# A change to a kernel

A Trainium2 kernel in raw Bass. Each change is traced through the code before it is run; then its result is given, and at the end why.

## The inputs

From the reference program:

~~~python
kernel_name = 'mk_gnn_resnorm_d4_gnn_r32_14f152'
~~~

The reference program's inputs, by name, type and shape:

~~~text
x: float32 [3125, 96]
src: int32 [103125]
dst: int32 [103125]
edge_attr_96: float32 [103125, 96]
L0_gnn_W_self: float32 [96, 96]
L0_gnn_W_neigh: float32 [96, 96]
L0_gnn_b: float32 [96]
L1_gnn_Wq: float32 [96, 96]
L1_gnn_bq: float32 [96]
L1_gnn_Wk: float32 [96, 96]
L1_gnn_bk: float32 [96]
L1_gnn_We: float32 [96, 96]
L1_gnn_be: float32 [96]
L1_gnn_Wv: float32 [96, 96]
L1_gnn_bv: float32 [96]
L2_gnn_weight: float32 [96, 96]
L2_gnn_bias: float32 [96]
L3_gnn_W_lin: float32 [96, 96]
L3_gnn_b_lin: float32 [96]
L3_gnn_W_root: float32 [96, 96]
L3_gnn_b_root: float32 [96]
~~~

## The kernel

This version passes the check below. Parts that the changes do not touch are left out, as marked.

~~~python
import concourse.bass as bass
from concourse import mybir
from contextlib import ExitStack
def residual_gnn_kernel(nc, x_in, src_in, dst_in, ea_in, w_self, w_neigh, w_kvq, w_edge, w_gcn, w_lin_root, out, n_nodes, n_edges):
    fp32, bf16, i32 = mybir.dt.float32, mybir.dt.bfloat16, mybir.dt.int32
    fp16, u8 = mybir.dt.float16, mybir.dt.uint8
    ALU, ACT, AX = mybir.AluOpType, mybir.ActivationFunctionType, mybir.AxisListType.X
    P = 128
    D = 96
    H = 8
    HD = D // H
    NB = x_in.shape[0] // P
    NR = NB * P
    NT = src_in.shape[1]
    G = 5
    CG = 6
    CT = G * CG
    C = NT // CT
    HT = CT // 2
    KV_RING = 3
    USED0 = KV_RING + 1
    QSCALE = float(HD) ** -0.5
    PAD_DST = 1 << 20
    LAST_BASE = NR - P
    PASSES_MAX = (n_nodes - 1) // P + 1
    NH = (n_nodes + P - 1) // P
    SW = 16
    BT = 3
    BC = NT // BT
    KEYS = NH * SW
    ACT_H = 15
    ctx = ExitStack()
    with ctx:
        def sb(name, shape, dt=fp32):
            return ctx.enter_context(nc.sbuf_tensor(name, shape, dt))
        def pb(name, shape, dt=fp32):
            return ctx.enter_context(nc.psum_tensor(name, shape, dt))
        def sem(name):
            return ctx.enter_context(nc.semaphore(name))
        kv_tab = nc.dram_tensor("kv_tab", [NR, 2 * D], fp32, kind="Internal").ap()
        q_tab = nc.dram_tensor("q_tab", [NR, 3 * D], bf16, kind="Internal").ap()
        t2_tab = nc.dram_tensor("t2_tab", [NR, D], fp32, kind="Internal").ap()
        t3_tab = nc.dram_tensor("t3_tab", [NR, D], fp32, kind="Internal").ap()
        WA = D + 1
        WT = D + H
        sums = {0: nc.dram_tensor("sum0", [NR, WA], fp32, kind="Internal").ap(),
                1: nc.dram_tensor("sum1", [NR, WT], fp32, kind="Internal").ap(),
                2: nc.dram_tensor("sum2", [NR, WA], fp32, kind="Internal").ap(),
                3: nc.dram_tensor("sum3", [NR, WA], fp32, kind="Internal").ap()}
        tables = {0: x_in, 2: t2_tab, 3: t3_tab}
        def rows(ap):
            return ap.rearrange("(b p) d -> p b d", p=P)
        ident = sb("ident", [P, P])
        ident_b = sb("ident_b", [P, P], bf16)
        iota_i = sb("iota_i", [P, P], i32)
        iota_f = sb("iota_f", [P, P])
        key_i = sb("key_i", [P, KEYS], i32)
        iota_h = sb("iota_h", [P, KEYS], fp16)
        ones = sb("ones", [P, P])
        iota_6 = sb("iota_6", [P, P, 2 * BT], bf16)
        lo_h = sb("lo_h", [P, NT], bf16)
        zero_b = sb("zero_b", [P, P], bf16)
        first_f = sb("first_f", [1, BC])
        first_i = sb("first_i", [1, BC + 2], i32)
        degsum = sb("degsum", [P, 1])
        bad_f = sb("bad_f", [1, 1])
        bad_i = sb("bad_i", [1, 1], i32)
        outpart = sb("outpart", [P, NH])
        src_all = sb("src_all", [P, NT], i32)
        dst_all = sb("dst_all", [P, NT], i32)
        dst_f = sb("dst_f", [P, NT])
        slot0 = sb("slot0", [P, NT])
        slot = sb("slot", [P, NT])
        key = slot
        cmin = sb("cmin", [P, 2 * C])
        cred = sb("cred", [C, 2])
        cwide = sb("cwide", [C, 2, P])
        base0 = sb("base0", [P, C])
        base_f = sb("base_f", [1, C])
        base_i = sb("base_i", [1, C + 1], i32)
        span_f = sb("span_f", [1, C])
        span_m = sb("span_m", [1, 1])
        span_i = sb("span_i", [1, 1], i32)
        xa = sb("xa", [P, NB, D])
        ya = sb("ya", [P, NB, D])
        agg = sb("agg", [P, NB, WT])
# ... lines 87 to 92 left out
        parts = sb("parts", [P, NB, 3 * D + 2], bf16)
        MID, LOW, HIGH, ONE = 0, D, 2 * D, 3 * D
        counts = sb("counts", [P, NH, NH * P], u8)
        area = sb("area", [P, NB * 3 * D])
        kvq = area[:, :].rearrange("p (b d) -> p b d", d=3 * D)
        at = 0
        def carve(n):
            nonlocal at
            at += n
            return area[:, at - n:at]
        kv = carve(KV_RING * G * 2 * D).rearrange("p (r g d) -> p r g d", r=KV_RING, g=G)
        oh = carve(2 * G * P).rearrange("p (u g n) -> p u g n", u=2, g=G)
        ea = carve(KV_RING * G * P).rearrange("p (r n) -> p r n", r=KV_RING)
        prod = carve(2 * G * D).rearrange("p (u n) -> p u n", u=2)
        r3 = area[:, (KV_RING * 2 * D + 2 * P) * G:][:, 0:NB * D].rearrange("p (b d) -> p b d", d=D)
        block_b = area[:, 0:NH * P].bitcast(bf16).rearrange("p (u h n) -> p u h n", u=2, h=NH)
        BR = 4
        key_oh = area[:, 0:BR * BT * KEYS // 2].bitcast(bf16).rearrange("p (u t n) -> p u t n", u=BR, t=BT)
        lo_oh = area[:, BR * BT * KEYS // 2:][:, 0:2 * BT * P].bitcast(bf16).rearrange("p (u n t) -> p u n t", u=2, n=P)
        w_self_t = sb("w_self_t", [D + 1, D])
        w_neigh_t = sb("w_neigh_t", [D, D])
        w_kvq_t = sb("w_kvq_t", [D + 1, 3 * D])
        w_edge_t = sb("w_edge_t", [D + 1, D])
        w_gcn_t = sb("w_gcn_t", [D + 1, D])
        w_lr_t = sb("w_lr_t", [D + 1, 2 * D])
        xs = sb("xs", [P, 2, 2 * D])
        xT = sb("xT", [D + 1, 2, 2 * P])
        idx = sb("idx", [P, 2, HT], i32)
        oh_b = sb("oh_b", [P, 2, G, P], bf16)
        ohT = sb("ohT", [P, 2, G, P], bf16)
        q_land = sb("q_land", [P, 3 * D], bf16)
        q_win = sb("q_win", [P, 3 * D], bf16)
        sc = sb("sc", [P, 2, G * H])
        msg = sb("msg", [P, 2, G, WT])
        flush = sb("flush", [P, WT])
        lo_f = sb("lo_f", [P, NT])
        oh_hi = sb("oh_hi", [P, 2, G, NB], bf16)
        bank = [pb(f"bank{i}", [P, 512]) for i in range(8)]
        E_ps = [bank[0], bank[1]]
        Q_ps = [bank[2], bank[3]]
        T_ps = [bank[4][:, :].bitcast(bf16), bank[5][:, :].bitcast(bf16)]
        acc = bank[6]
        N_t = [bank[0], bank[1]]
        N_o = [bank[2], bank[3]]
        s_in_x, s_in_e, s_in_w, s_zeroed = sem("in_x"), sem("in_e"), sem("in_w"), sem("zeroed")
        s_zeros = sem("zeros_ready")
        s_pool = sem("pool_step")
        s_ident = sem("ident_ready")
        s_identb = sem("identb_ready")
        s_prep = sem("prep_step")
        s_prep_pe = sem("prep_transposed")
        s_base = sem("bases_ready")
        s_deg_oh, s_deg_mm = sem("deg_onehot"), sem("deg_summed")
        b_clear, b_oh, b_mm, b_fix, b_wr = (sem("counts_clear"), sem("window_onehot"), sem("window_summed"),
                                            sem("window_joined"), sem("window_written"))
        d_go, d_cv, d_ca, d_mm, d_ea, d_st, d_ev = (sem("dense_parts"), sem("dense_block_dve"), sem("dense_block_act"),
                                              sem("dense_product"), sem("dense_high_part"), sem("dense_mid_part"), sem("dense_evicted"))
        s_degsum, s_total, s_bad = sem("degree_sums"), sem("total"), sem("bad_known")
        s_outdeg = sem("outdeg_step")
        d_parts = sem("dense_dve_step")
        deg_step = sem("outdeg_dve_step")
        s_tab2, s_tab3 = sem("t2_stored"), sem("t3_stored")
        block = ctx.enter_context(nc.Block())
        class Agg:
            def __init__(self, k):
                n = f"L{k}_"
                self.idx_ready = [sem(n + f"idx_ready{i}") for i in range(2)]
                self.gathered = [sem(n + f"gathered{i}") for i in range(KV_RING)]
                self.used = sem(n + "used")
                self.oh_ready = sem(n + "onehot")
                self.chunk_summed = sem(n + "chunk_summed")
                self.flush_ready = sem(n + "flush_ready")
                self.flushed = sem(n + "flushed")
                self.pass_ready = sem(n + "pass_ready")
                self.go = sem(n + "table_ready")
                self.step = sem(n + "dve_step")
        L = {k: Agg(k) for k in range(4)}
        A = L[1]
# ... lines 171 to 183 left out
        def passes(eng):
            eng.wait_ge(s_base, 1)
            span = eng.value_load(span_i[0:1, 0:1], min_val=0, max_val=n_nodes - 1)
            return eng.snap(span // P + 1, min_val=1, max_val=PASSES_MAX)
        def load_bad(eng):
            eng.wait_ge(s_bad, 1)
            return eng.value_load(bad_i[0:1, 0:1], min_val=0, max_val=1)
        def load_firsts(eng, c):
            return nc.values_load_multi_w_load_instructions(first_i[0:1, bass.ds(c, BR)], engines=[eng.engine],
                                                            min_val=0, max_val=n_nodes)[1]
        def wait_alone(eng, s, value):
            eng.wait_ge(s, value)
            eng.sem_inc(s_waited, 1)
        @block.sync
        def _(sp):
            sp.dma_start(dst_all[:, :], dst_in).then_inc(s_in_e, 16)
            sp.dma_start(src_all[:, :], src_in).then_inc(s_in_e, 16)
            sp.dma_start(xa[:, :, :], rows(x_in)).then_inc(s_in_x, 16)
            for t, w in ((w_self_t, w_self), (w_neigh_t, w_neigh), (w_kvq_t, w_kvq), (w_edge_t, w_edge),
# ... lines 203 to 210 left out
            def load_idx(a, it, c, h):
                sp.wait_ge(a.used, it * CG + h * (CG // 2) + 1)
                sp.dma_start(idx[:, h, :], src_in[:, bass.ds(c * CT + h * HT, HT)]).then_inc(a.idx_ready[h], 16)
            def aggregate(k):
                a = L[k]
                with sp.Fori(0, npass) as p:
                    with sp.Fori(0, C) as c:
                        it = sp.snap(p * C + c)
                        for h in range(2):
                            load_idx(a, it, c, h)
            def attention():
                a = A
                sp.wait_ge(a.go, 2)
                with sp.Fori(0, npass) as p:
                    wait_alone(sp, a.pass_ready, p + 1)
                    with sp.Fori(0, C) as c:
# ... lines 227 to 229 left out
                        sp.wait_ge(a.qwin, it + 1)
                        sp.dma_start(q_land[:, :], q_tab[bass.ds(b, P), :]).then_inc(a.q_ready, 16)
                        for g in range(CG):
                            if g == CG // 2:
# ... lines 234 to 238 left out
            def load_sums(k, w):
                sp.wait_ge(sums_whole[k], 1)
                sp.dma_start(agg[:, :, 0:w], rows(sums[k])).then_inc(sums_loaded[k], 16)
# ... lines 242 to 272 left out
        def _(pool):
            nc.gpsimd.memset(ident[:, :], 0.0).then_inc(s_pool, 1)
            nc.gpsimd.iota(iota_i[:, :], [[1, P]], base=0, channel_multiplier=0).then_inc(s_pool, 1)
            nc.gpsimd.iota(key_i[:, :], [[1, KEYS]], base=0, channel_multiplier=0).then_inc(s_pool, 1)
            pool.wait_ge(s_pool, 1)
            nc.gpsimd.affine_select(out=ident[:, :], in_=ident[:, :], compare_op=ALU.not_equal, fill=1.0, base=0,
                                    pattern=[[-1, P]], channel_multiplier=1).then_inc(s_ident, 1)
            nc.gpsimd.memset(counts[:, :, :].rearrange("p h n -> p (h n)").bitcast(i32), 0).then_inc(b_clear, 1)
            npass = passes(pool)
            def add_window(a, k, w, b, n):
                pool.wait_ge(a.flush_ready, n + 1)
                pool.dma_start(sums[k][bass.ds(b, P), :], flush[:, 0:w], accum_op=ALU.add).then_inc(a.flushed, 16)
            def run(k, table, w_row, w_sum):
                a = L[k]
                pool.wait_ge(a.go, 2 if k else 1)
                with pool.Fori(0, npass) as p:
                    wait_alone(pool, a.pass_ready, p + 1)
                    with pool.Fori(0, C) as c:
                        it = pool.snap(p * C + c)
                        for g in range(CG):
# ... lines 293 to 296 left out
                            for j in range(G):
                                col = (g % (CG // 2)) * G + j
                                pool.indirect_dma_start(
                                    kv[:, g % KV_RING, j, 0:w_row], None, table,
                                    bass.IndirectOffsetOnAxis(ap=idx[:, h, col:col + 1], axis=0)
                                    ).then_inc(a.gathered[g % KV_RING], 16)
                            if g == 4:
                                b = pool.value_load(base_i[0:1, bass.ds(c, 1)], min_val=0, max_val=LAST_BASE)
                                add_window(a, k, w_sum, b, p * (C + 1) + c)
                    b = pool.value_load(base_i[0:1, C:C + 1], min_val=0, max_val=LAST_BASE)
                    add_window(a, k, w_sum, b, p * (C + 1) + C)
                pool.wait_ge(a.flushed, npass * (16 * (C + 1)))
                nc.gpsimd.sem_inc(sums_whole[k], 1)
            pool.wait_ge(s_zeroed, 64)
            bad = load_bad(pool)
            with pool.If(bad):
                run(0, x_in, D, WA)
            run(1, kv_tab, 2 * D, WT)
            with pool.If(bad):
                run(2, t2_tab, D, WA)
            with pool.If(bad):
                run(3, t3_tab, D, WA)
        @block.scalar
        def _(act):
            nc.scalar.preload_act_table(ACT.Sqrt)
            act.wait_ge(b_clear, 1)
            act.wait_ge(b_oh, 1)
            def write_window(c, u, first):
                    act.wait_ge(b_fix, c + 1)
                    nc.scalar.copy(counts[:, :, bass.ds(first, SW)],
                                   bank[u][:, 0:KEYS].rearrange("p (h n) -> p h n", n=SW)).then_inc(b_wr, 1)
            with act.Fori(0, BC // BR) as i:
                firsts = load_firsts(act, i * BR)
                for w in range(BR):
                    write_window(i * BR + w, w, firsts[w])
            firsts = load_firsts(act, BC // BR * BR)
            for w in range(BC % BR):
                write_window(BC // BR * BR + w, w, firsts[w])
            def dense(m):
                def convert(b, u):
                    act.wait_ge(d_mm, b + (m * NH + 1))
                    nc.scalar.copy(block_b[:, u, 0:ACT_H, :], counts[:, 0:ACT_H, bass.ds(b * P, P)]).then_inc(d_ca, 1)
                def evict(b, u):
                    act.wait_ge(d_mm, b + (m * NH + 3))
                    nc.scalar.copy(agg[:, bass.ds(b, 1), 0:WA].rearrange("p o d -> p (o d)"),
                                   N_o[u][:, HIGH:HIGH + WA]).then_inc(d_ea, 1)
                act.wait_ge(d_go, m + 1)
                convert(0, 0)
                with act.Fori(0, NH // 2) as i:
                    for u in range(2):
                        convert(i * 2 + (u + 1), 1 - u)
                        evict(i * 2 + u, u)
                evict(NH - 1, 0)
            npass = passes(act)
            def node(m, ins):
                act.wait_ge(n_go, m + 1)
                with act.Fori(0, NB // 2) as i:
                    for u in range(2):
                        n = i * 2 + (u + m * NB)
                        act.wait_ge(n_tr, n + 1)
                        for k, src in enumerate(ins):
                            last = nc.scalar.copy(xs[:, u, k * D:(k + 1) * D],
                                                  src[:, bass.ds(i * 2 + u, 1), 0:D].rearrange("p o d -> p (o d)"))
                        last.then_inc(n_staged, 1)
                    for u in range(2):
                        n = i * 2 + (u + m * NB)
# ... lines 363 to 367 left out
            def root(ap):
                roots[0] += 1
                act.wait_ge(s_sqrt_in, roots[0])
                nc.scalar.activation(ap, ap, ACT.Sqrt).then_inc(s_sqrt, 1)
# ... lines 372 to 409 left out
                act.nop()
            with act.Else():
                dense(2)
            root(stat[:, 2, :])
        @block.tensor
        def _(pe):
            pe.wait_ge(s_ident, 1)
            pe.wait_ge(s_prep, 4)
            for m in range(2):
                last = nc.tensor.transpose(bank[m][0:C, 0:P], cmin[:, m * C:(m + 1) * C], ident[:, :])
            last.then_inc(s_prep_pe, 1)
            pe.wait_ge(s_prep, 8)
            for m in range(2):
                last = nc.tensor.transpose(bank[2 + m][:, 0:C], cwide[:, m, :], ident[0:C, 0:C])
            last.then_inc(s_prep_pe, 1)
            pe.wait_ge(s_prep, 15)
            nc.tensor.matmul(bank[4][:, 0:BC], ones[0:1, :], first_f[0:1, :], start=True, stop=True).then_inc(s_prep_pe, 1)
            def window(c, w):
                    pe.wait_ge(b_oh, c + 1)
                    pe.wait_ge(b_wr, c + 1)
                    for t in range(BT):
                        last = nc.tensor.matmul(bank[w][:, 0:KEYS], lo_oh[:, w // 2, :, (w % 2) * BT + t], key_oh[:, w, t, :],
                                                start=(t == 0), stop=(t == BT - 1))
                    last.then_inc(b_mm, 1)
            with pe.Fori(0, BC // BR) as i:
                for w in range(BR):
                    window(i * BR + w, w)
            for w in range(BC % BR):
                window(BC // BR * BR + w, w)
            def dense(m):
                def product(b, u):
                    n = b + m * NH
                    pe.wait_ge(d_ca, n + 1)
                    pe.wait_ge(d_cv, n + 1)
                    pe.wait_ge(d_ev, n + 1)
                    for h in range(NH):
                        last = nc.tensor.matmul(N_o[u][:, 0:ONE + 1], block_b[:, u, h, :], parts[:, h, 0:ONE + 1],
                                                start=(h == 0), stop=(h == NH - 1))
                    last.then_inc(d_mm, 1)
                with pe.Fori(0, NH // 2) as i:
                    for u in range(2):
                        product(i * 2 + u, u)
                product(NH - 1, 0)
            def out_degrees():
                pe.wait_ge(s_deg_oh, 1)
                nc.tensor.matmul(bank[7][:, 0:NB], zero_b[:, :], zero_b[:, 0:NB], start=True, stop=False,
                                 skip_group_check=True)
                with pe.Fori(0, NT // (2 * G)) as i:
                    for u in range(2):
                        pe.wait_ge(s_deg_oh, i * 2 + u + 2)
                        for j in range(G):
                            last = nc.tensor.matmul(bank[7][:, 0:NB], oh_b[:, u, j, :], oh_hi[:, u, j, :],
                                                    start=False, stop=False, skip_group_check=True)
                        last.then_inc(s_deg_mm, 1)
            npass = passes(pe)
            def aggregate(k):
                a = L[k]
                with pe.Fori(0, npass) as p:
                    with pe.Fori(0, C) as c:
                        it = pe.snap(p * C + c)
                        pe.wait_ge(a.flush_ready, p * (C + 1) + c + 1)
                        for g in range(CG):
# ... lines 472 to 474 left out
                            for j in range(G):
                                last = nc.tensor.matmul(acc[:, 0:WA], oh[:, g % 2, j, :], kv[:, r, j, 0:WA],
                                                        start=(g == 0 and j == 0), stop=(g == CG - 1 and j == G - 1))
                            last.then_inc(a.used, 1)
            def node(m, widths, n_out):
                pe.wait_ge(n_go, m + 1)
                with pe.Fori(0, NB // 2) as i:
                    for u in range(2):
# ... lines 483 to 485 left out
                        for k in range(len(widths)):
                            last = nc.tensor.transpose(N_t[u][0:D, k * P:(k + 1) * P], xs[:, u, k * D:(k + 1) * D],
                                                       ident[:, :])
                        last.then_inc(n_tr, 1)
                    for u in range(2):
                        n = i * 2 + (u + m * NB)
                        pe.wait_ge(n_xT, n + 3)
                        pe.wait_ge(n_ev, n + 1)
                        for k, (w, w_rows) in enumerate(widths):
                            last = nc.tensor.matmul(N_o[u][:, 0:n_out], xT[0:w_rows, u, k * P:(k + 1) * P], w[:, :],
                                                    start=(k == 0), stop=(k == len(widths) - 1))
                        last.then_inc(n_mm, 1)
            dense(0)
            pe.wait_ge(s_degsum, 1)
            nc.tensor.matmul(bank[4][0:1, 0:1], degsum[:, :], ones[:, 0:1], start=True, stop=True).then_inc(s_total, 1)
            bad = load_bad(pe)
            with pe.If(bad):
# ... lines 503 to 507 left out
            def segment(it, g):
                n = it * CG + g
                pe.wait_ge(a.used, n + USED0 + 1)
                pe.wait_ge(a.oh32, n + 3)
                for j in range(G):
                    last = nc.tensor.matmul(acc[:, 0:WT], oh[:, g % 2, j, :], msg[:, g % 2, j, :],
                                            start=(g == 0 and j == 0), stop=(g == CG - 1 and j == G - 1))
                last.then_inc(a.seg, 1)
            with pe.Fori(0, npass) as p:
                with pe.Fori(0, C) as c:
                    it = pe.snap(p * C + c)
                    for g in range(CG):
# ... lines 520 to 522 left out
                        for j in range(G):
                            last = nc.tensor.transpose(T_ps[u][:, j * P:(j + 1) * P], oh_b[:, u, j, :], ident_b[:, :])
                        last.then_inc(a.ohT_ps, 1)
                        pe.wait_ge(a.ea_ready[r], (it * 2 + g // KV_RING + 1) * 16)
                        pe.wait_ge(a.t1, n + 1)
                        for j in range(G):
                            last = nc.tensor.matmul(E_ps[u][:, j * D:(j + 1) * D], ea[0:D + 1, r, j * P:(j + 1) * P],
                                                    w_edge_t[:, :], start=True, stop=True)
                        last.then_inc(a.e_done, 1)
                        if g == 0:
                            pe.wait_ge(a.qwin, it + 2)
                        pe.wait_ge(a.ohT_sb, n + 3)
                        pe.wait_ge(a.t2, n + 1)
                        for j in range(G):
                            for part in range(3):
                                last = nc.tensor.matmul(Q_ps[u][:, j * D:(j + 1) * D], ohT[:, u, j, :],
                                                        q_win[:, part * D:(part + 1) * D],
                                                        start=(part == 0), stop=(part == 2))
                        last.then_inc(a.q_done, 1)
                        if g:
                            segment(it, g - 1)
# ... lines 544 to 558 left out
        @block.vector
        def _(dve):
            class Steps:
                def __init__(self, s, base=0):
                    self.s, self.n, self.base = s, 0, base
                def __call__(self, ins):
                    self.n += 1
                    ins.then_inc(self.s, 1)
                    dve.wait_ge(self.s, self.base + self.n)
            V = nc.vector
            V.memset(agg[:, :, :], 0.0).then_inc(s_zeros, 1)
            for s_ in (n_tr, n_xT, n_mm, n_ev):
                V.sem_inc(s_, 2)
            for k in range(4):
                V.sem_inc(L[k].used, USED0)
            V.sem_inc(A.e_done, KV_RING)
            V.sem_inc(A.qwin, 1)
            V.sem_inc(b_wr, BR)
            for s_ in (d_mm, d_ev):
                V.sem_inc(s_, 2)
            for s_ in (A.oh32, A.ohT_ps, A.ohT_sb, A.q_done, A.t1, A.t2, A.seg):
                V.sem_inc(s_, 2)
            prep = Steps(s_prep)
            dve.wait_ge(s_in_e, 32)
            prep(V.tensor_copy(dst_f[:, :], dst_all[:, :]))
            prep(V.tensor_reduce(cmin[:, 0:C], dst_f[:, :].rearrange("p (c t) -> p c t", t=CT), AX, ALU.min))
            prep(V.scalar_tensor_tensor(out=slot0[:, :], in0=dst_f[:, :], scalar=float(PAD_DST), in1=dst_f[:, :],
                                        op0=ALU.is_lt, op1=ALU.mult))
            prep(V.tensor_reduce(cmin[:, C:2 * C], slot0[:, :].rearrange("p (c t) -> p c t", t=CT), AX, ALU.max))
            dve.wait_ge(s_prep_pe, 1)
            prep(V.tensor_reduce(cred[:, 0:1], bank[0][0:C, 0:P], AX, ALU.min))
            prep(V.tensor_reduce(cred[:, 1:2], bank[1][0:C, 0:P], AX, ALU.max))
            for m in range(2):
                prep(V.tensor_copy(cwide[:, m, :], cred[:, m:m + 1].broadcast_to([C, P])))
            dve.wait_ge(s_prep_pe, 2)
            prep(V.tensor_copy(base0[:, :], bank[2][:, 0:C]))
            prep(V.tensor_tensor(span_f[:, :], bank[3][0:1, 0:C], base0[0:1, :], ALU.subtract))
            prep(V.tensor_reduce(span_m[:, :], span_f[:, :], AX, ALU.max))
            prep(V.tensor_tensor(slot0[:, :].rearrange("p (c t) -> p c t", t=CT),
                                 dst_f[:, :].rearrange("p (c t) -> p c t", t=CT),
                                 base0[:, :].unsqueeze(2).broadcast_to([P, C, CT]), ALU.subtract))
            prep(V.memset(base_i[:, :], 0))
            V.tensor_copy(span_i[:, :], span_m[:, :]).then_inc(s_base, 1)
            prep(V.memset(ones[:, :], 1.0))
            prep(V.tensor_scalar(first_f[:, :], dst_f[0:1, :].rearrange("p (c t) -> p c t", t=BT)[:, :, 0], float(n_nodes),
                                 None, ALU.min))
            dve.wait_ge(s_ident, 1)
            prep(V.tensor_copy(ident_b[:, :], ident[:, :]))
            prep(V.tensor_copy(iota_f[:, :], iota_i[:, :]))
            prep(V.tensor_copy(iota_h[:, :], key_i[:, :]))
            prep(V.memset(zero_b[:, :], 0.0))
            prep(V.memset(xT[D:D + 1, :, :], 1.0))
            prep(V.tensor_scalar(dst_all[:, :], src_all[:, :], P - 1, None, ALU.bitwise_and))
            prep(V.tensor_scalar(src_all[:, :], src_all[:, :], 7, None, ALU.logical_shift_right))
            prep(V.tensor_copy(lo_f[:, :], dst_all[:, :]))
            prep(V.tensor_copy(lo_h[:, :], dst_all[:, :]))
            prep(V.tensor_copy(iota_6[:, :, :], iota_f[:, :].unsqueeze(2).broadcast_to([P, P, 2 * BT])))
            dve.wait_ge(s_prep_pe, 3)
            prep(V.memset(first_i[:, :], 0))
            prep(V.tensor_copy(first_i[:, 0:BC], first_f[:, :]))
            prep(V.tensor_tensor(key[:, :].rearrange("p (c t) -> p c t", t=BT),
                                 dst_f[:, :].rearrange("p (c t) -> p c t", t=BT),
                                 bank[4][:, 0:BC].unsqueeze(2).broadcast_to([P, BC, BT]), ALU.subtract))
            prep(V.tensor_scalar(dst_f[:, :], key[:, :], float(SW), float(PAD_DST), ALU.is_ge, ALU.mult))
            prep(V.tensor_tensor(dst_f[:, :], dst_f[:, :], key[:, :], ALU.add))
            prep(V.tensor_scalar(key[:, :], key[:, :], 0.0, float(PAD_DST), ALU.is_lt, ALU.mult))
            prep(V.tensor_tensor(dst_f[:, :], dst_f[:, :], key[:, :], ALU.add))
            prep(V.scalar_tensor_tensor(out=key[:, :], in0=src_all[:, :], scalar=float(SW), in1=dst_f[:, :],
                                        op0=ALU.mult, op1=ALU.add))
            def onehot(dst, width, vals, at):
                return V.tensor_tensor(dst, iota_f[:, 0:width].unsqueeze(1).broadcast_to([P, G, width]),
                                       vals[:, bass.ds(at, G)].unsqueeze(2).broadcast_to([P, G, width]), ALU.is_equal)
            def low_onehots(c, u):
                V.tensor_tensor(lo_oh[:, u, :, :], iota_6[:, :, :],
                                lo_h[:, bass.ds(c * BT, 2 * BT)].unsqueeze(1).broadcast_to([P, P, 2 * BT]), ALU.is_equal)
            def window_onehots(c, u):
                for t in range(BT):
                    last = V.tensor_scalar(key_oh[:, u, t, :], iota_h[:, :], key[:, bass.ds(c * BT + t, 1)], None,
                                           ALU.is_equal)
                last.then_inc(b_oh, 1)
            def join(c, u, first):
                dve.wait_ge(b_mm, c + 1)
                dve.wait_ge(b_wr, c + BR)
                shared = bank[u][:, 0:KEYS].rearrange("p (h n) -> p h n", n=SW)[:, :, 0]
                V.tensor_tensor(shared, shared, counts[:, :, bass.ds(first, 1)].rearrange("p h o -> p (h o)"),
                                ALU.add).then_inc(b_fix, 1)
            dve.wait_ge(b_clear, 1)
            low_onehots(0, 0)
            window_onehots(0, 0)
            window_onehots(1, 1)
            with dve.Fori(0, BC // BR) as i:
                firsts = load_firsts(dve, i * BR)
                for w in range(BR):
                    if w % 2 == 0:
                        low_onehots(i * BR + (w + 2), (w // 2 + 1) % 2)
                    window_onehots(i * BR + (w + 2), (w + 2) % BR)
                    join(i * BR + w, w, firsts[w])
            firsts = load_firsts(dve, BC // BR * BR)
            join(BC - 2, 0, firsts[0])
            join(BC - 1, 1, firsts[1])
            dve.wait_ge(b_wr, BC + BR)
            def split(src, rest, st):
                st(V.tensor_copy(parts[:, :, HIGH:HIGH + D], src))
                st(V.tensor_tensor(rest, src, parts[:, :, HIGH:HIGH + D], ALU.subtract))
                st(V.tensor_copy(parts[:, :, MID:MID + D], rest))
                st(V.tensor_tensor(rest, rest, parts[:, :, MID:MID + D], ALU.subtract))
                st(V.tensor_copy(parts[:, :, LOW:LOW + D], rest))
            def dense(m, src, st):
                split(src, agg[:, :, 0:D], st)
                st(V.memset(agg[:, NH:NB, :], 0.0))
                st(V.memset(parts[:, :, ONE:ONE + 1], 1.0))
                V.sem_inc(d_go, 1)
                def convert(b, u):
                    dve.wait_ge(d_mm, b + (m * NH + 1))
                    V.tensor_copy(block_b[:, u, ACT_H:NH, :], counts[:, ACT_H:NH, bass.ds(b * P, P)]).then_inc(d_cv, 1)
                def evict(b, u):
                    n = b + m * NH
                    row = agg[:, bass.ds(b, 1), 0:D].rearrange("p o d -> p (o d)")
                    dve.wait_ge(d_mm, n + 3)
                    dve.wait_ge(d_ea, n + 1)
                    V.tensor_tensor(row, row, N_o[u][:, MID:MID + D], ALU.add).then_inc(d_st, 1)
                    dve.wait_ge(d_st, n + 1)
                    V.tensor_tensor(row, row, N_o[u][:, LOW:LOW + D], ALU.add).then_inc(d_ev, 1)
                convert(0, 0)
                with dve.Fori(0, NH // 2) as i:
                    for u in range(2):
                        convert(i * 2 + (u + 1), 1 - u)
                        evict(i * 2 + u, u)
                evict(NH - 1, 0)
                dve.wait_ge(d_ev, (m + 1) * NH + 2)
            def out_degrees():
                st = Steps(deg_step)
                st(V.tensor_scalar(slot[:, :], slot0[:, :], float(n_nodes), float(PAD_DST), ALU.is_ge, ALU.mult))
                st(V.tensor_tensor(slot[:, :], slot[:, :], src_all[:, :], ALU.add))
                V.sem_inc(s_deg_oh, 1)
                V.sem_inc(s_deg_mm, 2)
# ... lines 695 to 702 left out
            def start_pass_state(k):
                a = L[k]
                st = Steps(a.step)
                st(V.tensor_copy(slot[:, :], slot0[:, :]))
                st(V.tensor_copy(base_f[:, :], base0[0:1, :]))
                return st
            def open_pass(k, p):
                a = L[k]
                st = Steps(a.step, p * 4 + 3)
                st(V.tensor_scalar(base_i[0:1, 1:C + 1], base_f[:, :], float(LAST_BASE), None, ALU.min))
                st(V.memset(flush[:, :], 0.0))
                V.sem_inc(a.pass_ready, 1)
                V.sem_inc(a.flush_ready, 1)
            def close_pass(k, p):
                dve.wait_ge(L[k].flushed, (p + 1) * (16 * (C + 1)))
                st = Steps(L[k].step, p * 4 + 5)
                st(V.tensor_scalar(slot[:, :], slot[:, :], float(-P), None, ALU.add))
                st(V.tensor_scalar(base_f[:, :], base_f[:, :], float(P), None, ALU.add))
            def copy_window(a, p, c, n, w):
                dve.wait_ge(a.flushed, (p * (C + 1) + c + 1) * 16)
                V.tensor_copy(flush[:, 0:w], acc[:, 0:w]).then_inc(a.flush_ready, 1)
# ... lines 724 to 739 left out
            def root(ins):
                roots[0] += 1
                ins.then_inc(s_sqrt_in, 1)
                dve.wait_ge(s_sqrt, roots[0])
            def layer_norm(y, dst):
                wide = stat[:, 0, :].unsqueeze(2).broadcast_to([P, NB, D])
                st(V.tensor_reduce(stat[:, 0, :], y, AX, ALU.add))
                st(V.tensor_scalar(stat[:, 0, :], stat[:, 0, :], 1.0 / D, None, ALU.mult))
                st(V.tensor_tensor(y, y, wide, ALU.subtract))
                st(V.tensor_tensor(sq, y, y, ALU.mult))
                st(V.tensor_reduce(stat[:, 1, :], sq, AX, ALU.add))
                root(V.tensor_scalar(stat[:, 2, :], stat[:, 1, :], 1.0 / D, 1e-5, ALU.mult, ALU.add))
                st(V.reciprocal(stat[:, 3, :], stat[:, 2, :]))
                st(V.tensor_tensor(dst, y, stat[:, 3, :].unsqueeze(2).broadcast_to([P, NB, D]), ALU.mult))
            def node(m, n_out, evict):
                with dve.Fori(0, NB // 2) as i:
                    for u in range(2):
                        dve.wait_ge(n_mm, i * 2 + (u + m * NB + 3))
                        evict(i * 2 + u, N_o[u]).then_inc(n_ev, 1)
                dve.wait_ge(n_ev, (m + 1) * NB + 2)
            st = Steps(n_step)
            def blk(t, b, w=D):
                return t[:, bass.ds(b, 1), 0:w].rearrange("p o d -> p (o d)")
            def dense_or_edges(k, m):
                with dve.If(bad):
                    aggregate(k)
                    dve.wait_ge(sums_loaded[k], 16)
                with dve.Else():
                    dense(m, ya[:, :, :], Steps(d_parts, 7 * (m - 1)))
# ... lines 769 to 784 left out
            V.tensor_tensor(agg[:, :, 0:D], agg[:, :, 0:D], stat[:, 0, :].unsqueeze(2).broadcast_to([P, NB, D]),
                            ALU.mult).then_inc(n_go, 1)
            node(0, D, lambda b, ps: V.tensor_tensor(blk(ya, b), blk(xa, b), ps[:, 0:D], ALU.add))
            layer_norm(ya[:, :, :], xa[:, :, :])
# ... lines 789 to 799 left out
            def scores(it, g):
                u, r, n = g % 2, g % KV_RING, it * CG + g
                dve.wait_ge(a.e_done, n + KV_RING + 1)
                dve.wait_ge(a.gathered[r], (it * 2 + g // KV_RING + 1) * (16 * G))
                pr = prod[:, u, :].rearrange("p (g d) -> p g d", g=G)
                V.tensor_tensor(pr, kv[:, r, :, 0:D], E_ps[u][:, 0:G * D].rearrange("p (g d) -> p g d", g=G),
                                ALU.mult).then_inc(a.t1, 1)
            def reduce_scores(it, g):
                u, n = g % 2, it * CG + g
                dve.wait_ge(a.q_done, n + 3)
                dve.wait_ge(a.t1, n + 3)
                V.tensor_tensor(prod[:, u, :], prod[:, u, :], Q_ps[u][:, 0:G * D], ALU.mult).then_inc(a.t2, 1)
                dve.wait_ge(a.t2, n + 3)
                V.tensor_reduce(sc[:, u, :], prod[:, u, :].rearrange("p (s d) -> p s d", d=HD), AX,
                                ALU.add).then_inc(a.red, 1)
                dve.wait_ge(a.red, n + 1)
                V.tensor_scalar(sc[:, u, :], sc[:, u, :], -5.0, 5.0, ALU.max, ALU.min).then_inc(a.sc, 1)
            def messages(it, g):
                u, r, n = g % 2, g % KV_RING, it * CG + g
                dve.wait_ge(a.exp, n + 1)
                w = msg[:, u, :, D:WT].unsqueeze(3).broadcast_to([P, G, H, HD])
                V.tensor_tensor(msg[:, u, :, 0:D].rearrange("p g (h d) -> p g h d", h=H),
                                kv[:, r, :, D:2 * D].rearrange("p g (h d) -> p g h d", h=H), w,
                                ALU.mult).then_inc(a.used, 1)
            def slots(it, c, g):
                n = it * CG + g
                dve.wait_ge(a.ohT_ps, n + 1)
                dve.wait_ge(a.oh32, n + 1)
                onehot(oh_b[:, g % 2, :, :], P, slot, c * CT + g * G).then_inc(a.oh_ready, 1)
            PIECES = 3
            SLICE = -(-n_nodes // (C * PIECES))
            def out_degree_piece(p, c, k):
                V.tensor_reduce(outpart[:, :], counts[:, :, bass.ds(c * (PIECES * SLICE) + k * SLICE, SLICE)], AX,
                                ALU.add).then_inc(s_outdeg, 1)
                dve.wait_ge(s_outdeg, p * (2 * PIECES * C + 1) + c * (2 * PIECES) + (2 * k + 2))
                V.tensor_tensor(outdeg[:, 0:NH], outdeg[:, 0:NH], outpart[:, :], ALU.add).then_inc(s_outdeg, 1)
            with dve.Fori(0, npass) as p:
                open_pass(1, p)
# ... lines 838 to 864 left out
            V.tensor_tensor(ya[:, :, :], xa[:, :, :], dinv_out[:, :].unsqueeze(2).broadcast_to([P, NB, D]),
                            ALU.mult).then_inc(s_t2, 1)
            dve.wait_ge(s_t2, 1)
            dense_or_edges(2, 1)
            V.tensor_tensor(agg[:, :, 0:D], agg[:, :, 0:D], dinv_in[:, :].unsqueeze(2).broadcast_to([P, NB, D]),
                            ALU.mult).then_inc(n_go, 1)
            node(2, D, lambda b, ps: V.tensor_tensor(blk(ya, b), blk(xa, b), ps[:, 0:D], ALU.add))
            layer_norm(ya[:, :, :], xa[:, :, :])
            V.sem_inc(n_go, 1)
            def evict3(b, ps):
                V.tensor_copy(blk(r3, b), ps[:, D:2 * D])
                return V.tensor_copy(blk(ya, b), ps[:, 0:D])
            node(3, 2 * D, evict3)
            V.tensor_tensor(ya[:, :, :], ya[:, :, :], dinv_in[:, :].unsqueeze(2).broadcast_to([P, NB, D]),
                            ALU.mult).then_inc(s_t3, 1)
            dve.wait_ge(s_t3, 1)
            dense_or_edges(3, 2)
# ... lines 882 to 887 left out
def kernel(x, src, dst, edge_attr_96, L0_gnn_W_self, L0_gnn_W_neigh, L0_gnn_b, L1_gnn_Wq, L1_gnn_bq, L1_gnn_Wk, L1_gnn_bk,
# ... lines 889 to 894 left out
    P, NR, NT, E, N = 128, 26 * 128, 810, 103125, 3125
    A = np.asarray
    def edges(a, fill):
        padded = np.full((NT * P,), fill, np.int32)
        padded[:E] = A(a)
        return np.ascontiguousarray(padded.reshape(NT, P).T)
    def with_bias(w, b):
        return np.ascontiguousarray(np.concatenate([A(w), A(b)[None, :]], axis=0))
# ... lines 903 to 921 left out
    args = [nc.dram_tensor(n, list(a.shape), mb.dt.from_np(a.dtype), kind="ExternalInput").ap() for n, a in arrays.items()]
    out = nc.dram_tensor("out", [N, 96], mb.dt.float32, kind="ExternalOutput").ap()
# ... lines 924 to 927 left out
~~~

## The check

Each version is built for the chip and then run in the instruction-level simulator with its race detector on. The run must end, and the outputs must be finite and agree with the reference within bounds. A version can fail by a data race, a semaphore race, a deadlock, NaN or inf, wrong values, a read of memory that it has not written, or a refusal by the build. The simulator fills memory that was never written with NaN and refuses most reads of bytes that still belong to an earlier tile. The race detector takes semaphore waits and drains, with what follows from them, as order. Queue order serves between TensorE's matmuls and transposes, except in the row-tile case below; on another engine it does not order a compute instruction's write after an earlier compute instruction's read, whatever the distance. It also counts as data races, when nothing orders them, two engines on one PSUM bank and 32-partition quadrant, reads included; two matmuls from different row tiles of one tiling mode into one bank and quadrant; and two Pool instructions in which different Q7 cores both read or both write the same 16 partitions, the cores being counted from each operand's start partition. A wait on an engine's compute instruction covers its earlier compute instructions. Most reads of SBUF or PSUM bytes last written under another tensor's name are refused, padding included.

## Change 1, to the kernel above

~~~diff
--- before.py
+++ after.py
@@ -65,6 +65,9 @@
         degsum = sb("degsum", [P, 1])
         bad_f = sb("bad_f", [1, 1])
         bad_i = sb("bad_i", [1, 1], i32)
+        carry = sb("carry", [P, BC])
+        carry_h = sb("carry_h", [P, BC], bf16)
+        iota_c = sb("iota_c", [P, NH, 1], bf16)
         outpart = sb("outpart", [P, NH])
         src_all = sb("src_all", [P, NT], i32)
         dst_all = sb("dst_all", [P, NT], i32)
@@ -108,7 +111,8 @@
         block_b = area[:, 0:NH * P].bitcast(bf16).rearrange("p (u h n) -> p u h n", u=2, h=NH)
         BR = 4
         key_oh = area[:, 0:BR * BT * KEYS // 2].bitcast(bf16).rearrange("p (u t n) -> p u t n", u=BR, t=BT)
-        lo_oh = area[:, BR * BT * KEYS // 2:][:, 0:2 * BT * P].bitcast(bf16).rearrange("p (u n t) -> p u n t", u=2, n=P)
+        lo_oh = area[:, BR * BT * KEYS // 2:][:, 0:BR * BT * P].bitcast(bf16).rearrange("p (u n t) -> p u n t", u=BR, n=P)
+        carry_oh = area[:, BR * BT * (KEYS // 2 + P):][:, 0:NH * BC // 2].bitcast(bf16).rearrange("p (h c) -> p h c", h=NH)
         w_self_t = sb("w_self_t", [D + 1, D])
         w_neigh_t = sb("w_neigh_t", [D, D])
         w_kvq_t = sb("w_kvq_t", [D + 1, 3 * D])
@@ -143,8 +147,8 @@
         s_prep_pe = sem("prep_transposed")
         s_base = sem("bases_ready")
         s_deg_oh, s_deg_mm = sem("deg_onehot"), sem("deg_summed")
-        b_clear, b_oh, b_mm, b_fix, b_wr = (sem("counts_clear"), sem("window_onehot"), sem("window_summed"),
-                                            sem("window_joined"), sem("window_written"))
+        b_clear, b_oh, b_mm, b_wr = (sem("counts_clear"), sem("window_onehot"), sem("window_summed"),
+                                            sem("window_written"))
         d_go, d_cv, d_ca, d_mm, d_ea, d_st, d_ev = (sem("dense_parts"), sem("dense_block_dve"), sem("dense_block_act"),
                                               sem("dense_product"), sem("dense_high_part"), sem("dense_mid_part"), sem("dense_evicted"))
         s_degsum, s_total, s_bad = sem("degree_sums"), sem("total"), sem("bad_known")
@@ -322,7 +326,7 @@
             act.wait_ge(b_clear, 1)
             act.wait_ge(b_oh, 1)
             def write_window(c, u, first):
-                    act.wait_ge(b_fix, c + 1)
+                    act.wait_ge(b_mm, c + BR + 1)
                     nc.scalar.copy(counts[:, :, bass.ds(first, SW)],
                                    bank[u][:, 0:KEYS].rearrange("p (h n) -> p h n", n=SW)).then_inc(b_wr, 1)
             with act.Fori(0, BC // BR) as i:
@@ -425,17 +429,22 @@
             pe.wait_ge(s_prep, 15)
             nc.tensor.matmul(bank[4][:, 0:BC], ones[0:1, :], first_f[0:1, :], start=True, stop=True).then_inc(s_prep_pe, 1)
             def window(c, w):
-                    pe.wait_ge(b_oh, c + 1)
-                    pe.wait_ge(b_wr, c + 1)
-                    for t in range(BT):
-                        last = nc.tensor.matmul(bank[w][:, 0:KEYS], lo_oh[:, w // 2, :, (w % 2) * BT + t], key_oh[:, w, t, :],
-                                                start=(t == 0), stop=(t == BT - 1))
-                    last.then_inc(b_mm, 1)
-            with pe.Fori(0, BC // BR) as i:
-                for w in range(BR):
-                    window(i * BR + w, w)
-            for w in range(BC % BR):
-                window(BC // BR * BR + w, w)
+                bank_w = bank[w % BR][:, 0:KEYS]
+                pe.wait_ge(b_oh, c + 1)
+                pe.wait_ge(b_wr, c + 1)
+                for t in range(BT):
+                    nc.tensor.matmul(bank_w, lo_oh[:, w // 2, :, (w % 2) * BT + t], key_oh[:, w % BR, t, :],
+                                     start=(t == 0), stop=False, skip_group_check=True)
+                before = (w - 1) % (2 * BR)
+                nc.tensor.matmul(bank_w.rearrange("p (h n) -> p h n", n=SW)[:, :, 0],
+                                 lo_oh[:, before // 2, :, (before % 2) * BT + BT - 1],
+                                 carry_oh[:, :, bass.ds(c, 1)].rearrange("p h o -> p (h o)"),
+                                 start=False, stop=True, skip_group_check=True).then_inc(b_mm, 1)
+            with pe.Fori(0, BC // (2 * BR)) as i:
+                for w in range(2 * BR):
+                    window(i * (2 * BR) + w, w)
+            for w in range(BC % (2 * BR)):
+                window(BC // (2 * BR) * (2 * BR) + w, w)
             def dense(m):
                 def product(b, u):
                     n = b + m * NH
@@ -574,6 +583,7 @@
             V.sem_inc(A.e_done, KV_RING)
             V.sem_inc(A.qwin, 1)
             V.sem_inc(b_wr, BR)
+            V.sem_inc(b_mm, BR)
             for s_ in (d_mm, d_ev):
                 V.sem_inc(s_, 2)
             for s_ in (A.oh32, A.ohT_ps, A.ohT_sb, A.q_done, A.t1, A.t2, A.seg):
@@ -619,6 +629,14 @@
             prep(V.tensor_tensor(key[:, :].rearrange("p (c t) -> p c t", t=BT),
                                  dst_f[:, :].rearrange("p (c t) -> p c t", t=BT),
                                  bank[4][:, 0:BC].unsqueeze(2).broadcast_to([P, BC, BT]), ALU.subtract))
+            tile_before = dst_f[:, :].rearrange("p (c t) -> p c t", t=BT)[:, 0:BC - 1, BT - 1]
+            prep(V.memset(carry[:, :], float(PAD_DST)))
+            prep(V.tensor_tensor(carry[:, 1:BC], tile_before, bank[4][:, 1:BC], ALU.not_equal))
+            prep(V.scalar_tensor_tensor(out=carry[:, 1:BC], in0=carry[:, 1:BC], scalar=float(PAD_DST),
+                                        in1=src_all[:, :].rearrange("p (c t) -> p c t", t=BT)[:, 0:BC - 1, BT - 1],
+                                        op0=ALU.mult, op1=ALU.add))
+            prep(V.tensor_copy(carry_h[:, :], carry[:, :]))
+            prep(V.tensor_copy(iota_c[:, :, 0], iota_f[:, 0:NH]))
             prep(V.tensor_scalar(dst_f[:, :], key[:, :], float(SW), float(PAD_DST), ALU.is_ge, ALU.mult))
             prep(V.tensor_tensor(dst_f[:, :], dst_f[:, :], key[:, :], ALU.add))
             prep(V.tensor_scalar(key[:, :], key[:, :], 0.0, float(PAD_DST), ALU.is_lt, ALU.mult))
@@ -628,34 +646,25 @@
             def onehot(dst, width, vals, at):
                 return V.tensor_tensor(dst, iota_f[:, 0:width].unsqueeze(1).broadcast_to([P, G, width]),
                                        vals[:, bass.ds(at, G)].unsqueeze(2).broadcast_to([P, G, width]), ALU.is_equal)
-            def low_onehots(c, u):
-                V.tensor_tensor(lo_oh[:, u, :, :], iota_6[:, :, :],
-                                lo_h[:, bass.ds(c * BT, 2 * BT)].unsqueeze(1).broadcast_to([P, P, 2 * BT]), ALU.is_equal)
-            def window_onehots(c, u):
+            def window_onehots(c, w):
+                dve.wait_ge(b_mm, c + 1)
+                if w % 2 == 0:
+                    V.tensor_tensor(lo_oh[:, w // 2, :, :], iota_6[:, :, :],
+                                    lo_h[:, bass.ds(c * BT, 2 * BT)].unsqueeze(1).broadcast_to([P, P, 2 * BT]), ALU.is_equal)
                 for t in range(BT):
-                    last = V.tensor_scalar(key_oh[:, u, t, :], iota_h[:, :], key[:, bass.ds(c * BT + t, 1)], None,
+                    last = V.tensor_scalar(key_oh[:, w % BR, t, :], iota_h[:, :], key[:, bass.ds(c * BT + t, 1)], None,
                                            ALU.is_equal)
                 last.then_inc(b_oh, 1)
-            def join(c, u, first):
-                dve.wait_ge(b_mm, c + 1)
-                dve.wait_ge(b_wr, c + BR)
-                shared = bank[u][:, 0:KEYS].rearrange("p (h n) -> p h n", n=SW)[:, :, 0]
-                V.tensor_tensor(shared, shared, counts[:, :, bass.ds(first, 1)].rearrange("p h o -> p (h o)"),
-                                ALU.add).then_inc(b_fix, 1)
+            st = prep
+            st(V.memset(lo_oh[:, BR - 1, :, :], 0.0))
+            st(V.tensor_tensor(carry_oh, iota_c[:, :, :].broadcast_to([P, NH, BC]),
+                               carry_h[:, :].unsqueeze(1).broadcast_to([P, NH, BC]), ALU.is_equal))
             dve.wait_ge(b_clear, 1)
-            low_onehots(0, 0)
-            window_onehots(0, 0)
-            window_onehots(1, 1)
-            with dve.Fori(0, BC // BR) as i:
-                firsts = load_firsts(dve, i * BR)
-                for w in range(BR):
-                    if w % 2 == 0:
-                        low_onehots(i * BR + (w + 2), (w // 2 + 1) % 2)
-                    window_onehots(i * BR + (w + 2), (w + 2) % BR)
-                    join(i * BR + w, w, firsts[w])
-            firsts = load_firsts(dve, BC // BR * BR)
-            join(BC - 2, 0, firsts[0])
-            join(BC - 1, 1, firsts[1])
+            with dve.Fori(0, BC // (2 * BR)) as i:
+                for w in range(2 * BR):
+                    window_onehots(i * (2 * BR) + w, w)
+            for w in range(BC % (2 * BR)):
+                window_onehots(BC // (2 * BR) * (2 * BR) + w, w)
             dve.wait_ge(b_wr, BC + BR)
             def split(src, rest, st):
                 st(V.tensor_copy(parts[:, :, HIGH:HIGH + D], src))
~~~

### Trace

1. The diff, hunk by hunk.
- SBUF: `carry` [128,270] fp32, `carry_h` bf16, `iota_c` [128,25,1] bf16.
- `area` views: `lo_oh` goes from 2 to 4 slots; `carry_oh` [128,25,270] is new.
- `b_fix` is removed.
- ACT `write_window` waits `b_mm >= c+BR+1` instead of `b_fix`.
- PE `window`: banks 0-3 by `w % BR`, a fourth matmul, trips of 8 windows.
- DVE seeds `b_mm` with 4.
- Five `prep` steps build the carry.
- DVE loses `join`; `window_onehots` waits `b_mm >= c+1` and builds the low one-hots itself; `lo_oh` slot 3 is cleared and `carry_oh` is built first.

2. Sizes. NT=810, BT=3, BC=270, NH=25, KEYS=400, BR=4. `area` has 26*288=7488 fp32 columns. `key_oh` takes 4*3*200=2400. `lo_oh` takes 1536, so it ends at 3936, and 3072 bf16 = 4*128*6. `carry_oh` starts at 12*(200+128)=3936 and takes 3375, ending at 7311; 6750 bf16 = 25*270. No view overlaps another and all fit.

3. SBUF space grows by 1080+540+50 bytes, about 1.7 KB. The printed tensors add up to about 206 KB: `counts` 80000, `area` 29952, `parts` 15080, `xa`/`ya` 19968, `agg` 10816, five edge arrays 16200, and the rest about 34000. The usable space is about 208 KiB. Lines 87 to 92 are left out, so the exact total cannot be formed; the printed part leaves room for the growth.

4. Carry values. Are the sources still the right ones? `tile_before` reads `dst_f` after `key = dst_f - first` and before `dst_f` is overwritten, so it holds raw destinations. It is 269 columns of stride 3, against `bank[4][:, 1:BC]`, also 269. `src_all` has already been shifted by 7, so it is the high part, 0..24. An equal edge gives `0*PAD + src_hi`; an unequal one gives PAD plus a small number, which in bf16 matches none of 0..24. Column 0 keeps PAD from the memset. Every step passes through `prep`, which waits. Only one input is in PSUM. PE's `s_prep` waits of 4, 8 and 15 precede these additions, so they do not shift.

5. `iota_c[:, :, 0]` is written from `iota_f[:, 0:25]` before the `carry_oh` comparison, which yields 1 where the high part matches. `carry_oh` and slot 3 of `lo_oh` are waited on through `st = prep`, before the first `b_oh`. All new memory therefore has a writer before its first read.

6. PE, first trip. c=0, w=0: `b_oh >= 1`, `b_wr >= 1` (seed 4). Three matmuls go into bank 0, start on t=0 only. `before` = 7: slot 3, t=5, the cleared slot, times `carry_oh` column 0, all zeros. The product is finite. At c=1, `before`=0: slot 0, t=2, the last tile of block 0. At c=8, `before`=7: slot 3, t=5, the last tile of block 7. These are the right tiles.

7. Accumulation. The t=0 matmul covers all 400 columns with start and sets their bits; the carry matmul has start=False and hits columns 0,16,...,384. The Trainium skill's PSUM page says that a matmul without `first_mm` adds where the bit is set, strided outputs included. Output [128,25] and moving [128,25] agree. One bank, full rows, bf16 operands: legal.

8. DVE slot reuse. At c the wait `b_mm >= c+1` with seed 4 means windows through c-4 are done. `key_oh[c%4]` was last read by c-4: free. `lo_oh[w//2]`, rewritten at even c, held blocks c-8 and c-7, last read as carry by window c-6: done. At c=8, slot 0 needs windows 0,1,2 finished, and windows through 4 are. At c=6, slot 3 needs window 0, and windows through 2 are done.

9. Tail. 33 trips of 8 give 264 windows; BC%8=6 gives c=264..269. The last `lo_h` read, at c=268, is columns 804..809 of 810. ACT does 67*4 plus 2 windows, and its u = c%4 agrees with PE's w%4.

10. PE against ACT. `b_wr >= c+1` with seed 4 means ACT has read window c-4 from that bank. ACT waits `b_mm >= c+5`, i.e. window c complete with its carry, since the increment is on the fourth matmul. DVE no longer touches banks 0-3 here. No bank is shared at once. The wait chain c → c-4 has no cycle.

11. The `b_mm` seed. Could PE increment before DVE's 4? PE's first increment needs `b_oh >= 1`, which DVE raises after the seed. So every wait has one meaning. At the end b_wr is 274, which DVE awaits before `block_b` reuses `area`; through ACT's `b_mm` waits that covers PE's carry reads too.

12. What did `b_fix` also order? Formerly `join` waited `b_wr >= c+BR`, so ACT's write c-1 was done before write c. Now two ACT copies to overlapping columns of `counts` follow each other: with `first` about 11.6 apart and 16 wide, some 4 columns overlap. Is this write-after-write a race? Both are writes on one engine, which never reads `counts` in this phase, so no write follows an earlier read. The PSUM page calls the ScalarE queue strict FIFO, and the check says that a wait on an instruction covers its earlier ones, i.e. completion in order. The check names write-after-read as unserved and is silent on this pair. It stays the open risk.

13. Values. An average in-degree of 33 puts the run equal to `first[c]` entirely in the last tile of block c-1 unless a degree exceeds 128. Window c then overwrites that column with its own count plus the carry, the full count. The padded block 269 has first 3125 and preceding pad destinations, which differ, so its carry is zero. Should counts come out short, the degree total and `bad` exist; their deciding lines are left out.

14. Weighing. Slots, counts, PSUM flags and first reads all close. The riskiest new access is the back-to-back overlapping `counts` write on ACT, resting on ScalarE's strict FIFO and ordered completion; the next is the `lo_oh` slot reuse, closed by `dve.wait_ge(b_mm, c + 1)`. The forecast is a pass, with a data race as the main alternative.

Verdict before the run: it passes the check (chance of passing: 69 in 100).

### Result

The version failed with a data race.

~~~text
RaceCondition: Single-core race (core 0)
WRITE(counts) without proper synchronization with prior op WRITE(counts) which is Activation instruction #1, but this WRITE is only synchronized with Activation instructions through #0.
Prior Instruction I-1237 : ACT TensorCopy out=[dt.uint8@counts_set:R[Activation_tmp_1238][[80000, 128], [3200, 25], [1, 16]]] in=[dt.float32@bank0_set:[[512, 128], [1, 400]]]  update:S[window_written]++1
Current Instruction I-1243 : ACT TensorCopy out=[dt.uint8@counts_set:R[Activation_tmp_1244][[80000, 128], [3200, 25], [1, 16]]] in=[dt.float32@bank1_set:[[512, 128], [1, 400]]]  update:S[window_written]++1
~~~

## Trying a fix

Step 12 left this pair open: `counts` writes #0 (bank0) and #1 (bank1), 16 columns wide, with overlapping ranges. The message shows #1 synchronized only through #0, so not after write #1 of its count. A repair can have each copy wait for the previous `b_wr` increment.

~~~diff
--- before.py
+++ after.py
@@ -328,4 +328,5 @@
             def write_window(c, u, first):
                     act.wait_ge(b_mm, c + BR + 1)
+                    act.wait_ge(b_wr, c + BR)
                     nc.scalar.copy(counts[:, :, bass.ds(first, SW)],
                                    bank[u][:, 0:KEYS].rearrange("p (h n) -> p h n", n=SW)).then_inc(b_wr, 1)
~~~

With the seed of 4, `b_wr >= c + BR` holds exactly when copies 0 to c-1 have completed, so overlapping `counts` writes become ordered. Copy 0 needs only the seed, and no cycle arises, since each copy waits for an earlier one. Later increments of `b_wr` come from copies behind the wait. No space is added. The remaining risk is a fault hidden so far in the carry values or in left-out lines; slot reuse recounts clean. Chance of passing: 87 in 100.

The patched version passed the check.

The pass confirms that each ACT copy into `counts` now follows the completion of the copy before it, which cures the fault; the patched version was not run on a chip. It gives up any overlap between successive copies and keeps the carry matmul. The try's "writes #0 (bank0) and #1 (bank1)" misnumbers them: in the message #1 is the prior write, from bank0, and the write synchronized only through #0 is the current one, from bank1. No other printed place needs mending.

## Why change 1 failed

The check's own rule decides: waits and drains, with what follows from them, give order, and queue order serves only between TensorE instructions. Before the change, `join` protected the copies: it waited `dve.wait_ge(b_wr, c + BR)` before its increment of `b_fix`, on which ACT waited.

The Trainium skill's PSUM page calls ScalarE's queue strict FIFO, but its ScalarE page has back-to-back ACTIVATEs overlap; harm on a chip stays unclear.

The trace in hindsight. Step 12 reached the exact place and called it the open risk, but did not apply the check's rule to it. It quoted the lost wait, computed the overlap of some 4 columns, and then leaned on "strict FIFO" and completion in order.

FIFO describes the queue. The sentence that a wait on an instruction covers its earlier ones needs a wait to exist, and ACT had none on its own latest writes. The check was not silent on the pair: it lists waits and drains as order and grants queue order only to TensorE. Its extra remark about a write after a read does not exempt two writes.

Step 10 already held the arithmetic: `b_wr >= c+1` with seed 4 reaches only write c-4. Applied to ACT's own writes, it leaves c-3 to c-1 unordered before write c.

Step 14 then ranked this as the riskiest access and still forecast a pass on the same FIFO claim. The slot reuse in step 8 holds, and the patched version keeps that layout unchanged.

To carry over. When a change deletes a cross-engine handshake, check whether one of its waits also ordered the consumer's successive overlapping writes. Under this check, on any engine but TensorE, a write after a write to the same bytes needs a drain or a wait that covers the earlier write: on its own increment, on that of a later compute instruction of the same engine, or through another engine that waited for one of these.
